# A change to a kernel

A Trainium2 kernel in raw Bass. Each change is traced through the code before it is run; then its result is given, and at the end why.

## The inputs

From the reference program:

~~~python
kernel_name = 'mk_cond_resid_d4_seqx_r8_2f5918'
~~~

The reference program's inputs, by name, type and shape:

~~~text
x: float32 [32, 32, 256]
itok_Bx257_0_4111: int32 [32, 257]
itok_B_37_3939: int32 [32]
itok_B_1_198: int32 [32]
itok_B_0_7: int32 [32]
fside_8xS_0: float32 [8, 32]
L0_cond_Wq: float32 [256, 256]
L0_cond_Wk: float32 [128, 256]
L0_cond_Wv: float32 [128, 256]
L0_cond_Wo: float32 [256, 256]
L0_cond_q_norm_scale: float32 [32]
L0_cond_k_norm_scale: float32 [32]
L0_cond_k_blocks: float32 [4112, 4, 16, 32]
L0_cond_v_blocks: float32 [4112, 4, 16, 32]
L1_cond_weights: float32 [200, 32, 32]
L2_cond_weights: float32 [8, 32, 32]
L3_cond_Wg: float32 [256, 1024]
L3_cond_Wu: float32 [256, 1024]
L3_cond_Wd: float32 [1024, 256]
L3_cond_Ag: float32 [8, 256, 16]
L3_cond_Bg: float32 [8, 16, 1024]
L3_cond_Au: float32 [8, 256, 16]
L3_cond_Bu: float32 [8, 16, 1024]
L3_cond_Ad: float32 [8, 1024, 16]
L3_cond_Bd: float32 [8, 16, 256]
~~~

## The kernel

This version passes the check below. Parts that the changes do not touch are left out, as marked.

~~~python
from contextlib import ExitStack
import concourse.bass as bass
import numpy as np
from concourse import mybir
F32 = mybir.dt.float32
F16 = mybir.dt.float16
F32R = mybir.dt.float32r
I32 = mybir.dt.int32
ALU = mybir.AluOpType
ACT = mybir.ActivationFunctionType
AX = mybir.AxisListType
P = 128
B, T, D = 32, 32, 256
H, G, HD = 8, 4, 32
GS = H // G
HALF = HD // 2
BLOCK, WINDOW = 16, 128
NBLK = 257
CACHE_BLOCKS = 16 * NBLK
GB = P // T
NG = B // GB
NPAIR = NG // 2
KD = D // P
SPAN = WINDOW + T
OLD = 9
SLOTS = 11
WIDTH = SLOTS * BLOCK
BT = 8
NT = B // BT
BK = BT * OLD
BP = BT * SLOTS
BACK = WINDOW // BLOCK
WS = 3
NW = B * WS
KV = 2 * G * HD
KH = G * HD
BELEMS = G * BLOCK * HD
NEW_ROWS = B * T
TILE_ROWS = BK * BLOCK
TILE_AT = B * T + TILE_ROWS * np.arange(B // BT)
FF = 1024
NF = FF // P
NR = 128
RANK = 16
SCALE = 256.0 ** -0.5
# ... lines 46 to 49 left out
PI_PARTS = (6.28125, 0.0019350051879882812, 3.019915981956753e-07)
# ... lines 51 to 53 left out
    at, where = 0, {}
# ... lines 55 to 64 left out
def tables():
    p = np.arange(P)
    a = np.zeros((P, C128_N), np.float32)
    def put(arr, where, name, v):
        lo, hi = where[name]
# ... lines 70 to 80 left out
    half = np.arange(HALF, dtype=np.float32) / np.float32(HALF)
# ... lines 82 to 104 left out
LOOP_ORDER = (
    [("kt", 0), "lora", "adapt", ("scores", 0), ("mask", 1), "gate0", ("den", 0), "up0", "gate1", "up1", "gate2", "up2",
     ("pt0", 0), "gate3", ("pt1", 0), "up3", ("pv", 0), "gate4", ("wo", 0), "up4", ("mix", 0), "gate5", "up5", ("kt", 1),
     "gate6", "up6", ("scores", 1), ("mask", 2), "gate7", ("den", 1), ("gather", 0), "up7", "down00", ("xt", 0), ("xf", 0),
# ... lines 109 to 115 stand in the diff
     ("high", "b1")])
FIRST_ORDER = (
# ... lines 118 to 128 left out
KHALF = NG // 2
VK_BANKS = (1, 2, 3, 4)
# ... lines 131 to 139 stand in the diff
    with ctx:
        def sb(name, shape, dt=F32):
            return ctx.enter_context(nc.sbuf_tensor(name, shape, dt))
        def share(*layers):
            sizes, made = [], []
            for layer in layers:
                with ExitStack() as inner:
                    made.append([inner.enter_context(nc.sbuf_tensor(name, shape, dt)) for name, shape, dt in layer])
                sizes.append(sum(-(-int(np.prod(shape[1:])) * (2 if dt == F16 else 4) // 32) * 8
                                 for _, shape, dt in layer))
            sb(f"place_of_{layers[0][0][0]}", [P, max(sizes)])
            return made
        def sem(name):
            return ctx.enter_context(nc.semaphore(name))
        table_rows = nc.dram_tensor("table_rows", (NEW_ROWS + NT * TILE_ROWS, KV), F32, kind="Internal").ap()
# ... lines 155 to 158 left out
        ones = sb("ones", [P, P])
        primer = sb("primer", [P, 3])
        def c1(name):
            return k128[:, C128[name][0]:C128[name][1]]
        def c9(name):
            return k96[:, C96[name][0]:C96[name][1]]
# ... lines 165 to 171 stand in the diff
            [("ad_raw", [P, NF * NR], F32)], [("ad_low", [P, NF * NR], F32R)])
        (a_raw,), (a_low,) = share([("a_raw", [P, 2 * KD * NR], F32)], [("a_low", [P, 2 * KD * NR], F32R)])
# ... lines 174 to 194 left out
        WEIGHTS = {"a": thirds((a_raw, a_high, a_low), slice(0, 2 * KD * NR)),
# ... lines 196 to 207 left out
        len_i = sb("len_i", [B, 2], I32)
        len_f = sb("len_f", [B, 2])
        bits = sb("bits", [B, 12], I32)
        cond_i = sb("cond_i", [B, 1], I32)
        subj_i = sb("subj_i", [B, 1], I32)
        subj_f = sb("subj_f", [B, 1])
        blk = sb("blk", [B, SLOTS])
        own_blk = sb("own_blk", [B, SLOTS, BT])
        wblk = sb("wblk", [B, B, WS])
        four_len = sb("four_len", [B, NG])
        diag_len = sb("diag_len", [B, B])
        diag_subj = sb("diag_subj", [B, B])
        scale_in_row = sb("scale_in_row", [1, 2, HD])
        scale_row = sb("scale_row", [1, 2, 2, HD])
        adapt = sb("adapt", [NR, B])
        thresh = sb("thresh", [P, B])
# ... lines 224 to 237 left out
        qscale = sb("qscale", [P, NG, 2 * GB])
# ... lines 239 to 241 left out
        blk_i = sb("blk_i", [BP, NT], I32)
        wblk_f = sb("wblk_f", [NW, 1])
        k_raw = early[:, 0:BELEMS]
        v_raw = early[:, BELEMS:2 * BELEMS]
# ... lines 246 to 249 left out
        written = sb("written", [NW, BLOCK])
        writes = sb("writes", [NW, BLOCK], F16)
        alive = sb("alive", [NW, BLOCK], F16)
        blk_diag = sb("blk_diag", [B, SLOTS, B])
        later_same = sb("later_same", [NW, NW], F16)
        same = sb("same", [NW, SLOTS, NT, BT], F16)
        moved_by = sb("moved_by", [B, WIDTH])
        rows = sb("rows", [B, WIDTH])
# ... lines 258 to 261 left out
        side_b = sb("side_b", [B, T])
        bias = sb("bias", [P, NG])
        R = range(2)
# ... lines 265 to 269 left out
        mask = (sb("mask0", [P, GB, SPAN]), mask1)
# ... lines 271 to 274 left out
        def twin(n):
            return int(n == 1)
        top = [sb(f"top{r}", [P, GB * 2]) for r in R]
        ntop = [sb(f"ntop{r}", [P, GB * 2]) for r in R]
        den = [sb(f"den{r}", [P, GB * 2]) for r in R]
# ... lines 280 to 303 left out
        psum = ctx.enter_context(nc.psum_tensor("bank", [P, 8, 512], F32))
        bank = [psum[:, n, :] for n in range(8)]
        lens_in = sem("lens_in")
        k32_in = sem("k32_in")
        k96_in = sem("k96_in")
        k128_in = sem("k128_in")
        masks_in = sem("masks_in")
        cond_in = sem("cond_in")
        subj_in = sem("subj_in")
        scale_in = sem("scale_in")
# ... lines 314 to 322 left out
        slot_ready = sem("slot_ready")
        slot_psum = sem("slot_psum")
        pos_ready = sem("pos_ready")
        pos_psum = sem("pos_psum")
        tab_in = sem("tab_in")
# ... lines 328 to 333 stand in the diff
        xt_psum = sem("xt_psum")
        xt_ready = sem("xt_ready")
        w_psum = sem("w_psum")
        w_ready = sem("w_ready")
        arg_ready = sem("arg_ready")
        sin_ready = sem("sin_ready")
        scale_ready = sem("scale_ready")
        scale_psum = sem("scale_psum")
        vk_psum = sem("vk_psum")
        v_ready = sem("v_ready")
        k_used = sem("k_used")
# ... lines 345 to 351 left out
        spread_ready = sem("spread_ready")
        qscale_psum = sem("qscale_psum")
        qscale_ready = sem("qscale_ready")
        qt_psum = sem("qt_psum")
        qt_ready = sem("qt_ready")
        later_ready = sem("later_ready")
        later_psum = sem("later_psum")
        alive_ready = sem("alive_ready")
# ... lines 360 to 365 left out
        place_ready = sem("place_ready")
# ... lines 367 to 373 left out
        mask_ready = sem("mask_ready")
        bias_psum = sem("bias_psum")
        bias_ready = sem("bias_ready")
# ... lines 377 to 422 left out
        def over(ap, axis, n):
            ap = ap.unsqueeze(axis)
            shape = list(ap.shape)
            shape[axis] = n
            return ap.broadcast_to(shape)
        LOW_BANKS, HIGH_BANKS = bank[0:4], bank[4:8]
# ... lines 429 to 433 left out
        def small(name, rows=P):
            at = SMALL[name]
            return psum[0:rows, at[0], at[1]:at[2]]
        blk_rows = psum[0:NW, 7, 0:NT * BP]
        wblk_rows = psum[0:NW, 7, NT * BP:NT * BP + NW]
        later_writes = small("later", NW)
# ... lines 440 to 443 left out
        def _(sp):
# ... lines 445 to 457 left out
            def scatter_rows(t):
                for raw, come, out_sem, at in ((k_raw, k_in, k_out, 0), (v_raw, v_in, v_out, KH)):
                    sp.wait_ge(come, 16 * (t + 1))
                    for g in range(G):
                        lo = int(TILE_AT[t])
                        sp.dma_start(table_rows[lo:lo + TILE_ROWS, at + g * HD:at + (g + 1) * HD].rearrange(
                            "(p o) d -> p o d", o=BLOCK),
                            raw[:, g * BLOCK * HD:(g + 1) * BLOCK * HD].rearrange("p (o d) -> p o d", d=HD)
                        ).then_inc(out_sem[t], 16)
            def new_rows(half):
                sp.wait_ge(v_ready, 2 * half + 2)
                sp.wait_ge(k_ready, half + 1)
                lo = half * NEW_ROWS // 2
                sp.dma_start(table_rows[lo:lo + NEW_ROWS // 2, :].rearrange("(g p) c -> p g c", p=P),
                             new_kv[:, 4 * half:4 * half + 4, :]).then_inc(new_out, 16)
            def mix_blocks():
                sp.wait_ge(mix_out, 32)
# ... lines 475 to 478 left out
                                     ).then_inc(mix_back, 16)
# ... lines 480 to 486 stand in the diff
            for n in range(2):
                sp.dma_start(mix_rows[n, :, :], mix_raw[:, n, :]).then_inc(mix_out, 16)
            for a, src in enumerate((Ag, Au)):
                for k in range(KD):
# ... lines 491 to 496 stand in the diff
            for a, src in enumerate((Bg, Bu)):
                sp.dma_start(b_raw[:, a * FF:(a + 1) * FF], src.rearrange("n r f -> (n r) f")).then_inc(w_in[f"b{a}"], 16)
# ... lines 499 to 504 left out
            sp.wait_ge(mixer_psum, 2)
# ... lines 506 to 509 left out
            sp.wait_ge(ssum_ready, SUMS)
# ... lines 511 to 513 left out
            sp.dma_start(bd_raw[:, :], Bd.rearrange("n r f -> (n r) f")).then_inc(w_in["bd"], 16)
            scatter_rows(3)
            def store(m):
                for r in R:
                    sp.wait_ge(y_ready, 2 * m + r + 1)
# ... lines 519 to 523 left out
            sp.wait_ge(y_out, 16 * NG)
        LOADS = {name: {"a": 2 * KD, "ad": NF}.get(name, 1) for name in SPLITS}
        @block.gpsimd
        def _(pool):
            pool.memset(ones[:, :], 1.0).then_inc(ones_set, 1)
            pool.memset(first_bd[:, :, :], 0.0).then_inc(zero_set, 1)
# ... lines 530 to 536 stand in the diff
            pool.wait_ge(blk_ready, 1)
            load_blocks(0)
            pool.wait_ge(cond_in, 16)
            pool.wait_ge(subj_in, 16)
            for n, (w, i) in enumerate(((w1, cond_i), (w2, subj_i))):
                pool.indirect_dma_start(mix_raw[:, n, :], None, w.rearrange("n c d -> n (c d)"),
# ... lines 543 to 553 stand in the diff
                seen = table_rows[0:NEW_ROWS + (t + 1) * TILE_ROWS, :]
# ... lines 555 to 561 left out
            def normalise(n, r):
                for half in range(2):
# ... lines 564 to 566 left out
                    scale = rden[r][:, 4 * half:4 * half + 4]
                    pool.tensor_tensor(v, v, over(scale, 2, P), ALU.mult).then_inc(prob_ready, 1)
                    pool.tensor_tensor(prob_near[twin(n)][:, :, s, :].rearrange("p c s i -> p s c i"),
                                       prob[twin(n)][:, s, :, P:SPAN],
                                       over(scale.rearrange("p (s c) -> p s c", c=2), 3, T),
                                       ALU.mult).then_inc(prob_ready, 1)
# ... lines 573 to 589 left out
        def _(act):
            act.dma_start(tab_i[:, :], table).then_inc(tab_in, 16)
            act.dma_start(k32[:, :], c32).then_inc(k32_in, 16)
            act.dma_start(xs[:, 0:4, :], x[0:16, :, :].rearrange("(g s) t d -> (s t) g d", s=GB)).then_inc(x_in[0], 16)
            for n, s in enumerate((ks, qs)):
                act.dma_start(scale_in_row[:, n, :], s.rearrange("(o d) -> o d", o=1)).then_inc(scale_in, 16)
            act.dma_start(subj_i[:, :], subj.rearrange("(b o) -> b o", o=1)).then_inc(subj_in, 16)
            act.dma_start(cond_i[:, :], cond.rearrange("(b o) -> b o", o=1)).then_inc(cond_in, 16)
            def take_xt(half, k):
                act.wait_ge(xt_psum, 2 * half + k + 1)
                act.copy(x_t[:, k, 4 * half:4 * half + 4, :].rearrange("p g t -> p (g t)"),
                         bank[1 + 2 * half + k][:, :]).then_inc(xt_ready, 1)
            act.wait_ge(ones_set, 1)
# ... lines 603 to 614 stand in the diff
                src = bank[VK_BANKS[i]][:, :].rearrange("p (t c) -> p t c", t=2)
                n = 2 * i % KHALF
                act.activation(sq[i // 2][:, n * KH:(n + 2) * KH].rearrange("p (t c) -> p t c", c=KH), src[:, :, KH:KV],
                               ACT.Square).then_inc(sq_ready, 1)
                act.copy(new_kv[:, 2 * i:2 * i + 2, KH:KV], src[:, :, 0:KH]).then_inc(v_ready, 1)
            def square_q(i):
                act.wait_ge(q_psum, i + 1)
                act.wait_ge(ssum_ready, i + 1)
                act.activation(sq[i % 2][:, :], bank[Q_BANKS[i]][:, :], ACT.Square).then_inc(sq_ready, 1)
            def root(at, lo, hi):
                act.wait_ge(meansq_ready, at)
                act.activation(rms[:, lo:hi], meansq[:, lo:hi], ACT.Sqrt).then_inc(rms_ready, 1)
            def take_qt(i):
                act.wait_ge(qt_psum, i + 1)
                src = bank[QT_BANKS[i]][:, :].rearrange("p (n s c) -> p (n s) c", n=2, s=GB)
                for c in range(2):
# ... lines 631 to 646 stand in the diff
            act.copy(w_o[:, :, :].rearrange("p h d -> p (h d)"), bank[7][:, :]).then_inc(w_ready, 1)
            act.wait_ge(bias_psum, 1)
            act.copy(bias[:, :], small("bias")).then_inc(bias_ready, 1)
# ... lines 650 to 654 left out
            def attention(stage, n, r, b, pair):
                first = isinstance(pair, int) and pair == 0
                if stage == "kt":
# ... lines 658 to 660 left out
                    act.copy(k_t[twin(n)][:, :, 0:P], b[0][:, :].rearrange("p (s i) -> p s i", s=GB)).then_inc(far_kt_ready, 1)
# ... lines 662 to 689 left out
            def ffn(piece, m):
# ... lines 691 to 693 left out
                if piece.startswith("up"):
                    f = int(piece[2:])
                    act.wait_ge(gu_psum, NF * m + f + 1)
                    act.activation(th[f % 3][:, :], FFN_BANKS[f % 3][:, 0:PAIR_TOK], ACT.Tanh,
                                   scale=0.5).then_inc(tanh_ready, 1)
# ... lines 699 to 705 left out
            def steps(order, m, pair):
                first_pair = order is START_ORDER
                for step in order:
# ... lines 709 to 712 left out
                    elif step[0] == "prod":
                        act.wait_ge(mixer_psum, step[1] + 1)
                        act.copy(mixer[:, 4 * step[1]:4 * step[1] + 4, :].rearrange("p g c -> p (g c)"),
                                 bank[MIX_BANKS[step[1]][1]][:, :]).then_inc(mixer_ready, 1)
# ... lines 717 to 726 left out
        def _(dve):
            count = [0]
            def then(ins):
                count[0] += 1
                ins.then_inc(vector_order, 1)
                dve.wait_ge(vector_order, count[0])
# ... lines 733 to 745 stand in the diff
            for k in range(7, -1, -1):
                width -= 1 << k
# ... lines 748 to 756 stand in the diff
            then(dve.scalar_tensor_tensor(angle[:, :, :], over(small("pos"), 2, HALF), c1("tok"),
                                          over(c1("freq"), 1, NG), ALU.add, ALU.mult))
            flat = angle[:, :, :].rearrange("p g f -> p (g f)")
            t1 = turn[:, :, :].rearrange("p g f -> p (g f)")
# ... lines 761 to 768 stand in the diff
            then(dve.tensor_scalar(wr_d[:, :], c9("off"), wr_off[:, 0:1], None, ALU.add))
            then(dve.tensor_scalar(wr_e[:, :], wr_d[:, :], c9("wrow"), None, ALU.add))
            then(dve.scalar_tensor_tensor(wr_f[:, :], wr_d[:, :], 0.0, wr_e[:, :], ALU.is_ge, ALU.mult))
            then(dve.scalar_tensor_tensor(written[:, :], wr_d[:, :], float(T - 1), wr_f[:, :], ALU.is_le, ALU.mult))
# ... lines 773 to 796 stand in the diff
                    last = dve.tensor_tensor(dst[:, n, :, :].rearrange("p g (a f) -> p g a f", a=2),
                                             over(trig[:, t, :, :], 2, 2),
                                             over(scale.rearrange("p (a f) -> p a f", a=2), 1, NG), ALU.mult)
                then(last)
            dve.wait_ge(scale_psum, 1)
# ... lines 802 to 807 stand in the diff
                    dve.tensor_tensor(dst_s[:, :, :, mine], src[:, :, :, other], over(rope_s[:, n, groups, mine], 2, nh),
                                      ALU.mult)
                return dve.tensor_tensor(dst_c, src, over(rope_c[:, n, groups, :], 2, nh), ALU.mult)
# ... lines 811 to 817 stand in the diff
                         slice(2 * i, 2 * i + 2), G).then_inc(k_used, 1)
# ... lines 819 to 826 left out
            def k_finish(j):
                lo, hi = 16 * j, 16 * (j + 1)
                sum_squares(j, 2 * j + 2, lo)
                mean_squares(j + 1, lo, hi)
                dve.wait_ge(k_used, 2 * j + 2)
# ... lines 832 to 834 left out
                then(dve.reciprocal(rstd[:, lo:hi], rms[:, lo:hi]))
# ... lines 836 to 843 stand in the diff
                              ALU.is_equal).then_inc(same_ready, 1)
# ... lines 845 to 848 left out
            dve.tensor_scalar(mix_raw[:, :, ::T + 1], mix_raw[:, :, ::T + 1], 1.0, None, ALU.add).then_inc(mix_eye, 1)
# ... lines 850 to 855 left out
            for k in (3, 2, 1, 0):
                width -= 1 << k
                last = dve.copy_predicated(rows[:, 0:width], over(bits[:, k], 1, width), rows[:, 1 << k:width + (1 << k)])
# ... lines 859 to 865 stand in the diff
                sum_squares(i, 4 + i + 1, NG * G + 16 * i)
            def q_rotate(i):
                dve.wait_ge(q_psum, NPAIR)
# ... lines 869 to 884 left out
            for c in range(2):
                for h in range(GS):
                    last = dve.tensor_tensor(q_spread[:, h, :, :, :, c].rearrange("p e n s -> p n s e"),
# ... lines 888 to 906 stand in the diff
                    dve.wait_ge(kt_psum, n + 1)
# ... lines 908 to 912 left out
                elif stage == "scores":
                    dve.wait_ge(mask_ready, n + 1)
# ... lines 915 to 927 left out
                elif stage == "den":
                    for half in range(2):
                        dve.wait_ge(exp_ready, 2 * n + half + 1)
                        q = slice(4 * half, 4 * half + 4)
                        dve.reciprocal(rden[r][:, q], den[r][:, q]).then_inc(rden_ready, 1)
# ... lines 933 to 949 left out
            def h_whole(m, f):
                b = FFN_BANKS[f % 3]
                at = NF * m + f + 1
# ... lines 953 to 992 left out
            def steps(order, m, pair):
                first_pair = order is START_ORDER
# ... lines 995 to 1000 stand in the diff
                    elif step[0] == "first":
                        dve.wait_ge(firstt_psum, step[1] + 1)
                        dve.tensor_copy(first_t[:, 4 * step[1]:4 * step[1] + 4, :].rearrange("p g c -> p (g c)"),
                                        bank[MIX_BANKS[step[1]][0]][:, :]).then_inc(firstt_ready, 1)
# ... lines 1005 to 1009 left out
            def take_low(name):
                dve.wait_ge(high_ready, SPLITS.index(name) + 1)
                raw, high, low = WEIGHTS[name]
                dve.tensor_tensor(low, raw, high.bitcast(F32), ALU.subtract).then_inc(split_ready, 1)
# ... lines 1014 to 1020 left out
        def _(pe):
            def keep_busy(times):
# ... lines 1023 to 1037 stand in the diff
                      ).then_inc(slot_psum, 1)
            pe.wait_ge(k128_in, 16)
# ... lines 1040 to 1044 left out
            for half in range(2):
                pe.wait_ge(x_in[half], 16)
                for k in range(KD):
                    for g in range(4):
# ... lines 1049 to 1056 stand in the diff
                        last = pe.matmul(bank[dst][:, t * D:(t + 1) * D], x_t[:, k, 2 * i + t, :], w_vkq[:, k, cols],
                                         start=(k == 0), stop=(k == KD - 1))
                last.then_inc(done, 1)
            def project_vk(i):
                pe.wait_ge(xt_ready, 2 + 2 * (i // 2))
                project(i, VK_BANKS[i], slice(0, KV), vk_psum)
# ... lines 1063 to 1072 stand in the diff
                        dst = bank[QT_BANKS[i]][:, n * GS * P:(n + 1) * GS * P].rearrange(
                            "p (s h t) -> p h s t", s=GB, h=GS)[:, h, :, :]
                        for k, part in enumerate((q_cos, q_sin)):
                            last = pe.matmul(dst, part[:, 2 * i + n, h * KH:(h + 1) * KH], ident, start=(k == 0),
                                             stop=(k == 1))
# ... lines 1078 to 1094 stand in the diff
                                        wq_raw[:, j, k * P:(k + 1) * P], ident)
            last.then_inc(w_psum, 1)
            pe.wait_ge(w_ready, 2)
            project_q(0)
            pe.wait_ge(alive_ready, 1)
            pe.wait_ge(same_ready, 1)
            for j in range(SLOTS):
                at = SMALL["rows"][1] + j * BLOCK
                last = pe.matmul(bank[0][0:B, at:at + BLOCK], same[:, j, :, :].rearrange("w t b -> w (t b)"), alive[:, :],
                                 start=True, stop=True)
# ... lines 1105 to 1111 stand in the diff
            for s in range(GB):
# ... lines 1113 to 1119 stand in the diff
                    last = pe.transpose(bank[7][:, h * D + a * P:h * D + (a + 1) * P], wo_raw[:, a, h, :], ident)
# ... lines 1121 to 1143 stand in the diff
                    pe.wait_ge(top_ready, 2)
                else:
# ... lines 1146 to 1157 left out
            def attention(stage, n, r, b, pair):
                first = isinstance(pair, int) and pair == 0
                if stage == "kt":
# ... lines 1161 to 1168 stand in the diff
                        pe.wait_ge(qt_ready, 3)
# ... lines 1170 to 1178 left out
                    pe.transpose(b[1][:, 0:P], near[r][:, 0:G * HD], ident).then_inc(kt_psum, 1)
                elif stage == "scores":
                    pe.wait_ge(far_kt_ready, n + 1)
                    pe.wait_ge(near_kt_ready, n + 1)
                    if first and r == 0:
# ... lines 1184 to 1190 stand in the diff
                            pe.wait_ge(mixer_ready, 2)
# ... lines 1192 to 1214 left out
                elif stage == "pv":
# ... lines 1216 to 1219 left out
                    for s in (1, 2, 3, 0):
                        if s == 0:
                            pe.wait_ge(pnear_ready, n + 1)
                        for g in range(G):
                            d = slice(g * HD, (g + 1) * HD)
                            pe.matmul(b[s][d, 0:2 * T], far[r][:, s, G * HD + g * HD:G * HD + (g + 1) * HD],
                                      p_far[r][:, s, g * 2 * T:(g + 1) * 2 * T], start=True, stop=False,
                                      tile_position=(0, g * HD))
                    for g in range(G):
                        d = slice(g * HD, (g + 1) * HD)
                        for s in range(GB):
                            i = slice(s * T, (s + 1) * T)
                            last = pe.matmul(b[s][d, 0:2 * T], near[r][i, G * HD + g * HD:G * HD + (g + 1) * HD],
                                             p_near[twin(n)][i, g * 2 * T:(g + 1) * 2 * T], start=False, stop=True,
                                             tile_position=(s * T, g * HD))
# ... lines 1235 to 1318 left out
            def steps(order, m, pair):
                first_pair = order is START_ORDER
# ... lines 1321 to 1326 stand in the diff
                        turn_first(step[1])
# ... lines 1328 to 1361 left out
~~~

## The check

Each version is built for the chip and then run in the instruction-level simulator with its race detector on. The run must end, and the outputs must be finite and agree with the reference within bounds. A version can fail by a data race, a semaphore race, a deadlock, NaN or inf, wrong values, a read of memory that it has not written, or a refusal by the build. The simulator fills memory that was never written with NaN and refuses most reads of bytes that still belong to an earlier tile.

## Change 1, to the kernel above

~~~diff
--- before.py
+++ after.py
@@ -109,7 +109,7 @@
      "down01", ("pt0", 1), "down10", ("pt1", 1), "down11", "down_lora0", ("pv", 1), ("gather", 1),
      "down_lora1", ("wo", 1), "tail0", ("mix", 1), "tail1", ("xt", 1), "tail2", ("xf", 1)])
 START_ORDER = (
-    [("mask", 0), ("kt", 0), ("scores", 0), ("mask", 1), ("kt", 1), ("den", 0), ("high", "a"), ("high", "g0"),
+    [("kt", 0), ("qscale", 0), ("scores", 0), ("mask", 1), ("kt", 1), ("den", 0), ("high", "a"), ("high", "g0"),
      ("scores", 1), ("first", 0), ("pt0", 0), ("prod", 0), ("pt1", 0), ("den", 1), ("gather", 0), ("load", 2), ("gather", 1),
      ("low", "a"), ("low", "g0"), ("pv", 0), ("pt0", 1), ("wo", 0), ("high", "b0"), ("pt1", 1), ("mix", 0), ("pv", 1),
      ("xt", 0), ("xf", 0), ("low", "b0"), ("wo", 1), ("high", "u0"), ("low", "u0"), ("mix", 1), ("xt", 1), ("xf", 1),
@@ -131,9 +131,9 @@
 Q_BANKS = (5, 6, 1, 2)
 QT_BANKS = (3, 4, 5, 6)
 MIX_BANKS = ((1, 1), (0, 2))
-SMALL = {"slots": (0, 0, NT), "writer": (0, 4, 8), "later": (0, 8, 24), "pos": (6, 0, NG), "lens": (6, 32, 64), "subj": (0, 64, 96),
-         "scale": (7, 352, 480), "rows": (0, 224, 224 + WIDTH), "place": (0, 400, 400 + B + NG), "bias": (0, 440, 448),
-         "qscale": (0, 448, 512)}
+SMALL = {"slots": (0, 0, NT), "writer": (0, 4, 8), "later": (0, 8, 24), "pos": (6, 0, NG), "lens": (6, 32, 64), "subj": (6, 64, 96),
+         "scale": (6, 128, 256), "rows": (0, 224, 224 + WIDTH), "place": (0, 400, 400 + B + NG), "bias": (7, 0, 8),
+         "qscale": (7, 64, 128)}
 def build(nc, x, table, lens, cond, subj, side, Wq, Wk, Wv, Wo, qs, ks, kb, vb, w1, w2,
           Wg, Wu, Wd, Ag, Bg, Au, Bu, Ad, Bd, c128, c96, c32, out):
     ctx = ExitStack()
@@ -165,7 +165,7 @@
         def c3(name):
             return k32[:, C32[name][0]:C32[name][1]]
         ident = c1("ident")
-        (gu_raw,), (gu_low,) = share([("gu_raw", [P, 2 * KD, FF], F32)], [("gu_low", [P, 2 * KD, FF], F32R)])
+        (v_laid,), (gu_raw,), (gu_low,) = share([("v_laid", [BK, BLOCK, KH], F32)], [("gu_raw", [P, 2 * KD, FF], F32)], [("gu_low", [P, 2 * KD, FF], F32R)])
         (b_raw,), (b_low,) = share([("b_raw", [NR, 2 * FF], F32)], [("b_low", [NR, 2 * FF], F32R)])
         (sq0, sq1), (ad_raw,), (ad_low,) = share(
             [("sq0", [P, KHALF * KH], F32), ("sq1", [P, KHALF * KH], F32)],
@@ -328,6 +328,7 @@
         blk_ready = sem("blk_ready")
         k_in = sem("k_in")
         v_in = sem("v_in")
+        v_turned = sem("v_turned")
         k_out = [sem(f"k_out{t}") for t in range(NT)]
         v_out = [sem(f"v_out{t}") for t in range(NT)]
         new_out = sem("new_out")
@@ -480,7 +481,17 @@
             def gate_up(name, src, a, c):
                 sp.dma_start(gu_raw[:, a * KD:(a + 1) * KD, c], src.rearrange("(k p) f -> p k f", p=P)[:, :, c]
                              ).then_inc(w_in[name], 16)
-            scatter_rows(0)
+            def first_rows():
+                lo = int(TILE_AT[0])
+                sp.wait_ge(k_in, 16)
+                for g in range(G):
+                    sp.dma_start(table_rows[lo:lo + TILE_ROWS, g * HD:(g + 1) * HD].rearrange("(p o) d -> p o d", o=BLOCK),
+                                 k_raw[:, g * BLOCK * HD:(g + 1) * BLOCK * HD].rearrange("p (o d) -> p o d", d=HD)
+                                 ).then_inc(k_out[0], 16)
+                sp.wait_ge(v_turned, 1)
+                sp.dma_start(table_rows[lo:lo + TILE_ROWS, KH:KV].rearrange("(p o) c -> p o c", o=BLOCK), v_laid[:, :, :]
+                             ).then_inc(v_out[0], 16)
+            first_rows()
             new_rows(0)
             new_rows(1)
             sp.wait_ge(mix_eye, 1)
@@ -491,6 +502,7 @@
                     at = (a * KD + k) * NR
                     sp.dma_start(a_raw[:, at:at + NR].rearrange("p (n r) -> p n r", r=RANK),
                                  src[:, k * P:(k + 1) * P, :].rearrange("n p r -> p n r")).then_inc(w_in["a"], 16)
+            sp.wait_ge(v_out[0], 16)
             gate_up("g0", Wg, 0, lower)
             sp.wait_ge(zero_set, 2)
             mix_blocks()
@@ -530,7 +542,9 @@
             pool.memset(second_bd[:, :, :], 0.0).then_inc(zero_set, 1)
             def load_blocks(t):
                 for dst, src, seen, done in ((k_raw, kb, k_out, k_in), (v_raw, vb, v_out, v_in)):
-                    if t:
+                    if t == 1 and done is v_in:
+                        pool.wait_ge(v_turned, 1)
+                    elif t:
                         pool.wait_ge(seen[t - 1], 16 * G)
                     pool.indirect_dma_start(dst, None, src.rearrange("n g o d -> n (g o d)"),
                                             bass.IndirectOffsetOnAxis(ap=blk_i[0:BK, t:t + 1], axis=0)).then_inc(done, 16)
@@ -543,11 +557,14 @@
                                         bass.IndirectOffsetOnAxis(ap=i[:, :], axis=0)).then_inc(mix_in, 16)
             pool.indirect_dma_start(side_b[:, :], None, side,
                                     bass.IndirectOffsetOnAxis(ap=subj_i[:, :], axis=0)).then_inc(side_in, 16)
+            pool.wait_ge(v_in, 16)
+            pool.tensor_copy(v_laid[:, :, :].rearrange("p o (g d) -> p o g d", g=G),
+                             v_raw.rearrange("p (g o d) -> p o g d", g=G, o=BLOCK)).then_inc(v_turned, 1)
             def prepare(n, r):
                 t = n // 2
                 pool.wait_ge(place_ready, 1)
                 pool.wait_ge(k_out[t], 16 * G)
-                pool.wait_ge(v_out[t], 16 * G)
+                pool.wait_ge(v_out[t], 16 * G if t else 16)
                 pool.wait_ge(new_out, 32)
                 if t:
                     pool.wait_ge(o_psum, n - 1)
@@ -603,12 +620,13 @@
             act.activation(primer[:, 0:1], ones[:, 0:1], ACT.Sin)
             act.wait_ge(w_psum, 1)
             act.copy(w_vkq[:, :, 0:KV], bank[5][:, :].rearrange("p (k c) -> p k c", k=KD)).then_inc(w_ready, 1)
-            for half in range(2):
-                for k in range(KD):
-                    take_xt(half, k)
+            take_xt(0, 0)
+            take_xt(0, 1)
             act.wait_ge(arg_ready, 1)
             act.activation(trig[:, :, :, :].rearrange("p a g f -> p (a g f)"),
                            rest[:, :, :, :].rearrange("p a g f -> p (a g f)"), ACT.Sin).then_inc(sin_ready, 1)
+            take_xt(1, 0)
+            take_xt(1, 1)
             act.activation(primer[:, 1:2], ones[:, 0:1], ACT.Sqrt)
             def take_vk(i):
                 act.wait_ge(vk_psum, i + 1)
@@ -631,16 +649,18 @@
                     last = act.mul(q_bd[:, 2 * i:2 * i + 2, :, c, :, :].rearrange("p n s h t -> p (n s) (h t)"), src,
                                    c1("pair")[:, c:c + 1])
                 last.then_inc(qt_ready, 1)
-            for i in range(4):
-                take_vk(i)
+            take_vk(0)
+            take_vk(1)
             root(1, 0, KHALF * G)
+            take_vk(2)
+            take_vk(3)
             act.wait_ge(w_psum, 2)
             for h in range(GS):
                 last = act.copy(w_vkq[:, :, KV + h * KH:KV + (h + 1) * KH].rearrange("p k (g d) -> p k g d", g=G),
                                 bank[6][:, :].rearrange("p (k g h d) -> p k g h d", k=KD, g=G, h=GS)[:, :, :, h, :])
             last.then_inc(w_ready, 1)
+            root(2, KHALF * G, NG * G)
             square_q(0)
-            root(2, KHALF * G, NG * G)
             for i in range(1, 4):
                 square_q(i)
             act.wait_ge(w_psum, 3)
@@ -733,13 +753,8 @@
             dve.memset(tab_f[:, 0:BACK], 0.0)
             dve.memset(tab_f[:, BACK + NBLK:], 0.0)
             dve.wait_ge(lens_in, 16)
-            for k in range(12):
+            for k in range(4, 12):
                 dve.tensor_scalar(bits[:, k:k + 1], len_i[:, 0:1], k, 1, ALU.logical_shift_right, ALU.bitwise_and)
-            then(dve.tensor_scalar(len_i[:, 1:2], len_i[:, 0:1], BLOCK - 1, None, ALU.bitwise_and))
-            then(dve.tensor_copy(len_f[:, 0:2], len_i[:, 0:2]))
-            dve.wait_ge(k32_in, 16)
-            dve.tensor_scalar(four_len[:, :], c3("four"), len_f[:, 0:1], None, ALU.mult)
-            dve.tensor_scalar(diag_len[:, :], c3("eye32"), len_f[:, 0:1], None, ALU.mult).then_inc(pos_ready, 1)
             dve.wait_ge(tab_in, 16)
             then(dve.tensor_copy(tab_f[:, BACK:BACK + NBLK], tab_i[:, :]))
             width = SLOTS + 255
@@ -748,9 +763,19 @@
                 then(dve.copy_predicated(tab_f[:, 0:width], over(bits[:, 4 + k], 1, width),
                                          tab_f[:, 1 << k:width + (1 << k)]))
             then(dve.tensor_copy(blk[:, :], tab_f[:, 0:SLOTS]))
-            dve.tensor_tensor(own_blk[:, :, :], over(blk[:, :], 2, BT), over(c3("eighth"), 1, SLOTS), ALU.mult)
+            dve.wait_ge(k32_in, 16)
+            dve.tensor_tensor(own_blk[:, :, :], over(blk[:, :], 2, BT), over(c3("eighth"), 1, SLOTS), ALU.mult
+                              ).then_inc(slot_ready, 1)
+            then(dve.tensor_scalar(len_i[:, 1:2], len_i[:, 0:1], BLOCK - 1, None, ALU.bitwise_and))
+            then(dve.tensor_copy(len_f[:, 0:2], len_i[:, 0:2]))
+            dve.tensor_scalar(four_len[:, :], c3("four"), len_f[:, 0:1], None, ALU.mult)
+            dve.tensor_scalar(diag_len[:, :], c3("eye32"), len_f[:, 0:1], None, ALU.mult).then_inc(pos_ready, 1)
+            dve.wait_ge(slot_psum, 1)
+            dve.tensor_copy(blk_i[:, :], small("slots", BP)).then_inc(blk_ready, 1)
             dve.tensor_tensor(wblk[:, :, :], over(blk[:, BACK:SLOTS], 1, B), over(c3("eye32"), 2, WS), ALU.mult
                               ).then_inc(slot_ready, 1)
+            for k in range(4):
+                dve.tensor_scalar(bits[:, k:k + 1], len_i[:, 0:1], k, 1, ALU.logical_shift_right, ALU.bitwise_and)
             dve.wait_ge(k128_in, 16)
             dve.wait_ge(pos_psum, 1)
             dve.tensor_scalar(thresh[:, :], small("lens"), -BIG, BIG * WINDOW, ALU.mult, ALU.add)
@@ -761,8 +786,20 @@
             r2 = rest[:, :, :, :].rearrange("p a g f -> p a (g f)")
             then(dve.tensor_scalar(t1, flat, 1.0 / TWO_PI, MAGIC, ALU.mult, ALU.add))
             then(dve.tensor_scalar(t1, t1, -MAGIC, None, ALU.add))
-            dve.wait_ge(slot_psum, 1)
-            dve.tensor_copy(blk_i[:, :], small("slots", BP)).then_inc(blk_ready, 1)
+            then(dve.scalar_tensor_tensor(r2[:, 0, :], t1, -PI_PARTS[0], flat, ALU.mult, ALU.add))
+            then(dve.scalar_tensor_tensor(r2[:, 0, :], t1, -PI_PARTS[1], r2[:, 0, :], ALU.mult, ALU.add))
+            then(dve.scalar_tensor_tensor(r2[:, 0, :], t1, -PI_PARTS[2], r2[:, 0, :], ALU.mult, ALU.add))
+            then(dve.tensor_scalar(r2[:, 0, :], r2[:, 0, :], 3.1415925, -3.1415925, ALU.min, ALU.max))
+            then(dve.scalar_tensor_tensor(r2[:, 1, :], r2[:, 0, :], -1.0, r2[:, 0, :], ALU.mult, ALU.max))
+            dve.tensor_scalar(r2[:, 1, :], r2[:, 1, :], -float(np.pi / 2), None, ALU.add).then_inc(arg_ready, 1)
+            dve.wait_ge(scale_in, 32)
+            then(dve.tensor_scalar(scale_row[:, 0, :, :], scale_in_row[:, :, :], -1.0, -1.0, ALU.mult, ALU.add))
+            dve.tensor_copy(scale_row[:, 1, :, 0:HALF], scale_row[:, 0, :, HALF:HD])
+            dve.tensor_scalar(scale_row[:, 1, :, HALF:HD], scale_row[:, 0, :, 0:HALF], -1.0, None, ALU.mult)
+            dve.wait_ge(subj_in, 16)
+            then(dve.tensor_copy(subj_f[:, :], subj_i[:, :]))
+            dve.tensor_scalar(diag_subj[:, :], c3("eye32"), subj_f[:, 0:1], None, ALU.mult).then_inc(scale_ready, 1)
+            dve.wait_ge(slot_psum, 2)
             then(dve.tensor_copy(wblk_f[:, :], small("writer", NW)[:, 0:1]))
             dve.wait_ge(k96_in, 16)
             then(dve.tensor_tensor(wr_off[:, :], c9("wslot"), small("writer", NW)[:, 3:4], ALU.subtract))
@@ -773,24 +810,8 @@
             dve.tensor_scalar(writes[:, :], written[:, :], 0.0, None, ALU.is_gt)
             dve.scalar_tensor_tensor(later_same[:, :], wblk_rows, wblk_f[:, 0:1], c9("later"), ALU.is_equal, ALU.mult
                                      ).then_inc(later_ready, 1)
-            then(dve.scalar_tensor_tensor(r2[:, 0, :], t1, -PI_PARTS[0], flat, ALU.mult, ALU.add))
-            then(dve.scalar_tensor_tensor(r2[:, 0, :], t1, -PI_PARTS[1], r2[:, 0, :], ALU.mult, ALU.add))
-            then(dve.scalar_tensor_tensor(r2[:, 0, :], t1, -PI_PARTS[2], r2[:, 0, :], ALU.mult, ALU.add))
-            then(dve.tensor_scalar(r2[:, 0, :], r2[:, 0, :], 3.1415925, -3.1415925, ALU.min, ALU.max))
-            then(dve.scalar_tensor_tensor(r2[:, 1, :], r2[:, 0, :], -1.0, r2[:, 0, :], ALU.mult, ALU.max))
-            dve.tensor_scalar(r2[:, 1, :], r2[:, 1, :], -float(np.pi / 2), None, ALU.add).then_inc(arg_ready, 1)
             dve.tensor_tensor(blk_diag[:, :, :], over(blk[:, :], 2, B), over(c3("eye32"), 1, SLOTS), ALU.mult
                               ).then_inc(bdiag_ready, 1)
-            dve.wait_ge(later_psum, 1)
-            dve.scalar_tensor_tensor(alive[:, :], later_writes, 0.0, written[:, :], ALU.is_equal, ALU.mult
-                                     ).then_inc(alive_ready, 1)
-            dve.wait_ge(scale_in, 32)
-            then(dve.tensor_scalar(scale_row[:, 0, :, :], scale_in_row[:, :, :], -1.0, -1.0, ALU.mult, ALU.add))
-            dve.tensor_copy(scale_row[:, 1, :, 0:HALF], scale_row[:, 0, :, HALF:HD])
-            dve.tensor_scalar(scale_row[:, 1, :, HALF:HD], scale_row[:, 0, :, 0:HALF], -1.0, None, ALU.mult)
-            dve.wait_ge(subj_in, 16)
-            then(dve.tensor_copy(subj_f[:, :], subj_i[:, :]))
-            dve.tensor_scalar(diag_subj[:, :], c3("eye32"), subj_f[:, 0:1], None, ALU.mult).then_inc(scale_ready, 1)
             def rope_table(n):
                 for a, (dst, t) in enumerate(((rope_c, 1), (rope_s, 0))):
                     scale = small("scale")[:, a * 2 * HD:(a + 1) * 2 * HD].rearrange("p (n d) -> p n d", n=2)[:, n, :]
@@ -802,6 +823,7 @@
             dve.wait_ge(sin_ready, 1)
             dve.tensor_scalar(adapt[:, :], small("subj"), c1("adapter"), None, ALU.is_equal)
             rope_table(0)
+            rope_table(1)
             def products(dst_s, dst_c, src, n, groups, nh):
                 for a in range(2):
                     mine, other = slice(a * HALF, (a + 1) * HALF), slice((1 - a) * HALF, (2 - a) * HALF)
@@ -811,7 +833,7 @@
             def by_head(ap, nh):
                 return ap.rearrange("p t (h d) -> p t h d", h=nh)
             def k_products(i):
-                dve.wait_ge(v_ready, i + 1)
+                dve.wait_ge(vk_psum, i + 1)
                 n = slice(2 * i % KHALF, 2 * i % KHALF + 2)
                 products(by_head(k_sin[i // 2][:, n, :], G), by_head(k_cos[i // 2][:, n, :], G),
                          by_head(bank[VK_BANKS[i]][:, :].rearrange("p (t c) -> p t c", t=2)[:, :, KH:KV], G), 0,
@@ -836,8 +858,20 @@
                 dve.tensor_tensor(by_head(new_kv[:, 4 * j:4 * j + 4, 0:KH], G), by_head(k_sin[j][:, :, :], G),
                                   over(rstd[:, lo:hi].rearrange("p (t h) -> p t h", h=G), 3, HD), ALU.mult
                                   ).then_inc(k_ready, 1)
+            dve.wait_ge(masks_in, 16)
+            def make_mask(n):
+                if n == 1:
+                    dve.wait_ge(qt_psum, NPAIR)
+                for s in range(GB):
+                    last = dve.scalar_tensor_tensor(mask[twin(n)][:, s, :], c1("posbig"), thresh[:, GB * n + s:GB * n + s + 1],
+                                                    c1("hide"), ALU.subtract, ALU.min)
+                last.then_inc(mask_ready, 1)
             k_products(0)
+            dve.wait_ge(later_psum, 1)
+            dve.scalar_tensor_tensor(alive[:, :], later_writes, 0.0, written[:, :], ALU.is_equal, ALU.mult
+                                     ).then_inc(alive_ready, 1)
             k_products(1)
+            make_mask(0)
             k_finish(0)
             dve.wait_ge(brow_psum, 1)
             dve.tensor_scalar(same[:, :, :, :].rearrange("w j t b -> w (j t b)"), blk_rows, wblk_f[:, 0:1], None,
@@ -859,7 +893,6 @@
                 if k:
                     then(last)
             last.then_inc(shift_ready, 1)
-            rope_table(1)
             dve.wait_ge(place_psum, 1)
             dve.tensor_copy(place_i[:, :], small("place")).then_inc(place_ready, 1)
             def q_sums(i):
@@ -888,19 +921,13 @@
                                              over(q_rstd[:, :, h, c, :], 2, GB),
                                              over(over(c1("sample"), 1, NG), 3, 2), ALU.mult)
             last.then_inc(spread_ready, 1)
-            dve.wait_ge(qscale_psum, 1)
-            dve.tensor_scalar(qscale[:, :, :].rearrange("p n j -> p (n j)"), small("qscale"), SCALE, None, ALU.mult
-                              ).then_inc(qscale_ready, 1)
-            dve.wait_ge(masks_in, 16)
+            def take_qscale():
+                dve.wait_ge(qscale_psum, 1)
+                dve.tensor_scalar(qscale[:, :, :].rearrange("p n j -> p (n j)"), small("qscale"), SCALE, None, ALU.mult
+                                  ).then_inc(qscale_ready, 1)
+                dve.wait_ge(qscale_ready, 1)
             def row(ap, n):
                 return ap[:, n, :]
-            def make_mask(n):
-                if n == 1:
-                    dve.wait_ge(qt_psum, NPAIR)
-                for s in range(GB):
-                    last = dve.scalar_tensor_tensor(mask[twin(n)][:, s, :], c1("posbig"), thresh[:, GB * n + s:GB * n + s + 1],
-                                                    c1("hide"), ALU.subtract, ALU.min)
-                last.then_inc(mask_ready, 1)
             def attention(stage, n, r, b, pair):
                 first = isinstance(pair, int) and pair == 0
                 if stage == "kt":
@@ -995,6 +1022,8 @@
                 for step in order:
                     if isinstance(step, str):
                         ffn(step, m)
+                    elif step[0] == "qscale":
+                        take_qscale()
                     elif step[0] == "mask":
                         if 2 * m + 2 + step[1] < NG:
                             make_mask(2 * m + 2 + step[1])
@@ -1023,15 +1052,17 @@
                 for _ in range(times):
                     pe.matmul(bank[5][:, 0:P], ones[:, :], ones[:, :], start=True, stop=True)
             pe.wait_ge(ones_set, 1)
-            keep_busy(6)
+            keep_busy(8)
             pe.wait_ge(k32_in, 16)
+            pe.wait_ge(slot_ready, 1)
+            pe.matmul(small("slots", BP), own_blk[:, :, :].rearrange("s j b -> s (j b)"), c3("tile"), start=True, stop=True
+                      ).then_inc(slot_psum, 1)
             pe.wait_ge(pos_ready, 1)
-            pe.matmul(small("writer", NW)[:, 2:4], c3("spread_writer"), len_f[:, 0:2], start=True, stop=True)
             pe.matmul(small("pos"), c3("spread_four"), four_len[:, :], start=True, stop=True)
             pe.matmul(small("lens"), ones[0:B, :], diag_len[:, :], start=True, stop=True).then_inc(pos_psum, 1)
-            keep_busy(5)
-            pe.wait_ge(slot_ready, 1)
-            pe.matmul(small("slots", BP), own_blk[:, :, :].rearrange("s j b -> s (j b)"), c3("tile"), start=True, stop=True)
+            pe.wait_ge(slot_ready, 2)
+            pe.wait_ge(blk_ready, 1)
+            pe.matmul(small("writer", NW)[:, 2:4], c3("spread_writer"), len_f[:, 0:2], start=True, stop=True)
             pe.matmul(small("writer", NW)[:, 0:2], wblk[:, :, :].rearrange("s w n -> s (w n)"), ones[0:B, 0:2],
                       start=True, stop=True)
             pe.matmul(wblk_rows, ones[0:B, 0:NW], wblk[:, :, :].rearrange("s w n -> s (w n)"), start=True, stop=True
@@ -1049,8 +1080,10 @@
                         last = pe.transpose(bank[1 + 2 * half + k][:, g * P:(g + 1) * P],
                                             xs[:, 4 * half + g, k * P:(k + 1) * P], ident)
                     last.then_inc(xt_psum, 1)
-            pe.wait_ge(later_ready, 1)
-            pe.matmul(later_writes, later_same[:, :], writes[:, :], start=True, stop=True).then_inc(later_psum, 1)
+            pe.wait_ge(scale_ready, 1)
+            pe.matmul(small("scale"), ones[0:1, :], scale_row[:, :, :, :].rearrange("p a n d -> p (a n d)"),
+                      start=True, stop=True)
+            pe.matmul(small("subj"), ones[0:B, :], diag_subj[:, :], start=True, stop=True).then_inc(scale_psum, 1)
             def project(i, dst, cols, done):
                 for t in range(2):
                     for k in range(KD):
@@ -1063,10 +1096,12 @@
             def project_q(i):
                 if i >= 2:
                     pe.wait_ge(k_used, i - 1)
+                    pe.wait_ge(v_ready, i - 1)
                 project(i, Q_BANKS[i], slice(KV, 512), q_psum)
             def turn_q(i):
                 if i == 0:
                     pe.wait_ge(k_used, 4)
+                    pe.wait_ge(v_ready, 4)
                 pe.wait_ge(q_used, i + 1)
                 for n in range(2):
                     for h in range(GS):
@@ -1078,17 +1113,16 @@
                 last.then_inc(qt_psum, 1)
             pe.wait_ge(w_ready, 1)
             project_vk(0)
+            pe.wait_ge(later_ready, 1)
+            pe.matmul(later_writes, later_same[:, :], writes[:, :], start=True, stop=True).then_inc(later_psum, 1)
             project_vk(1)
             pe.wait_ge(bdiag_ready, 1)
             pe.matmul(blk_rows, ones[0:B, 0:NW], blk_diag[:, :, :].rearrange("s j m -> s (j m)"), start=True, stop=True
                       ).then_inc(brow_psum, 1)
-            pe.wait_ge(scale_ready, 1)
-            pe.matmul(small("scale"), ones[0:1, :], scale_row[:, :, :, :].rearrange("p a n d -> p (a n d)"),
-                      start=True, stop=True)
-            pe.matmul(small("subj"), ones[0:B, :], diag_subj[:, :], start=True, stop=True).then_inc(scale_psum, 1)
             project_vk(2)
             project_vk(3)
             pe.wait_ge(wq_in, 16)
+            pe.wait_ge(k_used, 1)
             for k in range(KD):
                 for j in range(2):
                     last = pe.transpose(bank[6][:, (2 * k + j) * P:(2 * k + j + 1) * P],
@@ -1105,7 +1139,6 @@
             last.then_inc(rows_psum, 1)
             project_q(1)
             project_q(2)
-            project_q(3)
             pe.wait_ge(shift_ready, 1)
             at = SMALL["place"][1]
             pe.transpose(bank[0][:, at:at + B], rows[:, 0:P], ident[0:B, 0:B])
@@ -1113,7 +1146,7 @@
                 last = pe.matmul(bank[0][s * T:(s + 1) * T, at + B:at + B + NG], rows[:, P:SPAN],
                                  c3("group")[:, s * NG:(s + 1) * NG], start=True, stop=True, tile_position=(0, s * T))
             last.then_inc(place_psum, 1)
-            pe.wait_ge(place_ready, 1)
+            project_q(3)
             pe.wait_ge(wo_in, 64)
             for h in range(GS):
                 for a in range(2):
@@ -1121,23 +1154,25 @@
             last.then_inc(w_psum, 1)
             turn_q(0)
             pe.wait_ge(side_in, 16)
+            pe.wait_ge(w_ready, 3)
             at = SMALL["bias"][1]
             for s in range(GB):
-                last = pe.matmul(bank[0][s * T:(s + 1) * T, at:at + NG], side_b[:, :], c3("group")[:, s * NG:(s + 1) * NG],
+                last = pe.matmul(bank[7][s * T:(s + 1) * T, at:at + NG], side_b[:, :], c3("group")[:, s * NG:(s + 1) * NG],
                                  start=True, stop=True, tile_position=(0, s * T))
             last.then_inc(bias_psum, 1)
             turn_q(1)
             turn_q(2)
-            pe.wait_ge(spread_ready, 1)
-            pe.wait_ge(bias_ready, 1)
-            at = SMALL["qscale"][1:]
-            for q in range(2 * GS):
-                e, h = q // GS, q % GS
-                last = pe.matmul(bank[0][q * T:(q + 1) * T, at[0]:at[1]], c1("eye"),
-                                 q_spread[:, h, e, :, :, :].rearrange("p n s c -> p (n s c)"), start=True, stop=True,
-                                 tile_position=(0, q * T))
-            last.then_inc(qscale_psum, 1)
             turn_q(3)
+            def spread_qscale():
+                pe.wait_ge(spread_ready, 1)
+                pe.wait_ge(bias_ready, 1)
+                at = SMALL["qscale"][1:]
+                for q in range(2 * GS):
+                    e, h = q // GS, q % GS
+                    last = pe.matmul(bank[7][q * T:(q + 1) * T, at[0]:at[1]], c1("eye"),
+                                     q_spread[:, h, e, :, :, :].rearrange("p n s c -> p (n s c)"), start=True, stop=True,
+                                     tile_position=(0, q * T))
+                last.then_inc(qscale_psum, 1)
             def turn_first(half):
                 if half == 0:
                     pe.wait_ge(mix_back, 2 * GB * 16)
@@ -1161,8 +1196,6 @@
                     pe.wait_ge(kv_in[r], (pair + 1) * (GB + 1) * 16)
                     if first and r == 0:
                         pe.wait_ge(place_ready, 1)
-                        pe.wait_ge(bias_ready, 1)
-                        pe.wait_ge(qscale_ready, 1)
                         pe.wait_ge(sq_ready, 8)
                         pe.wait_ge(q_used, NPAIR)
                     elif first:
@@ -1184,7 +1217,7 @@
                         pe.wait_ge(qt_ready, 1)
                     elif first:
                         pe.wait_ge(qt_ready, NPAIR)
-                        pe.wait_ge(w_ready, 3)
+                        pe.wait_ge(qscale_ready, 1)
                     else:
                         pe.wait_ge(x3_ready, n)
                         if n == 2:
@@ -1321,6 +1354,8 @@
                 for step in order:
                     if isinstance(step, str):
                         ffn(step, m)
+                    elif step[0] == "qscale":
+                        spread_qscale()
                     elif step[0] == "use":
                         pe.wait_ge(split_ready, SPLITS.index(step[1]) + 1)
                     elif step[0] == "first":
~~~

### Trace

1. The diff, in order.
- START_ORDER: ("mask",0) goes, ("qscale",0) comes after ("kt",0).
- SMALL: subj and scale move to bank 6; bias and qscale to bank 7.
- `share`: `v_laid` [72,16,128] overlays gu_raw and gu_low. New semaphore `v_turned`.
- SP: `first_rows` replaces `scatter_rows(0)`; `v_out[0]` is waited before g0.
- Pool: `load_blocks(1)` waits `v_turned` for v; a tensor_copy fills `v_laid`; `prepare` wants 16 on `v_out[0]`.
- ACT: `take_xt`, `take_vk`, `root` reordered.
- DVE: block list first, then lengths, angles, scales, writers; both rope tables early; `k_products` waits `vk_psum` instead of `v_ready`; `make_mask(0)` and `take_qscale` move.
- PE: slots, writer, scale, later, place and qscale matmuls move; `v_ready` waits added.

2. `v_laid` takes 16·128·4 = 8192 bytes; gu_raw takes 4·1024·4 = 16384, so the place does not grow. Could g0 land on `v_laid` too soon? Pool writes after `pool.wait_ge(v_in, 16)`; the store follows `sp.wait_ge(v_turned, 1)`; `sp.wait_ge(v_out[0], 16)` precedes `gate_up("g0", ...)` on the same queue. No other gate_up use is printed.

3. Counts for tile 0: k makes four DMAs, so `k_out[0]` = 64 = 16·G. v makes one, so `v_out[0]` = 16, and `16 * G if t else 16` agrees. `load_blocks(1)` waits 64 on `k_out[0]` for k and `v_turned` for v; the copy has then read v_raw. For t = 2, `v_out[1]` gets four DMAs from `scatter_rows(1)`. The copy is SBUF to SBUF on GpSimd, 72 partitions with three free dims, and the store's (p o) c layout matches g·HD+d columns. Pool reaches it after blk, cond and subj waits, none of them fed by SP past `first_rows` in the printed lines. The call sites of `load_blocks(1)` are left out.

4. Slots. DVE writes bits 4..11, and the eight shifts read `bits[:, 4 + k]` for k = 7..0: exactly those. `own_blk` raises slot_ready to 1; PE writes bank 0 and raises slot_psum to 1. DVE raises pos_ready, then copies `blk_i`. PE meanwhile writes pos and lens in bank 6, then `pe.wait_ge(blk_ready, 1)` holds the writer matmul off bank 0. wblk gives slot_ready 2, wblk_rows gives slot_psum 2. Is there a cycle? DVE's wait on slot_psum 1 needs only slot_ready 1, and PE's slot_ready 2 needs only slot_psum 1. All increments of each semaphore come from one engine. bits 0..3 are written well before the rows shift.

5. Bank 6. DVE reads lens and pos before it raises scale_ready; PE writes scale and subj after that wait. DVE reads scale and subj in `adapt` and in both rope tables, all ahead of `k_products(0)`. The next bank 6 write, the wq transposes, has `pe.wait_ge(k_used, 1)`. That write is ordered after every read.

6. Waiting order around scale and later. PE waits scale_ready after the x transposes; DVE gets there from pos_psum and the scale and subj loads, without slot_psum 2. Then slot_psum 2 is already issued by PE, later_ready follows, and bdiag follows. ACT takes xt half 0, waits arg_ready, takes half 1; project_vk(2) waits xt_ready 4. `alive` waits later_psum, which PE issues after project_vk(0). `root(1)` waits `k_finish(0)`, which needs sq_ready 2 from `take_vk(0)` and `take_vk(1)`, now before it. `root(2)` needs k_finish(1), with sq_ready 4 already raised. No cycle here.

7. The v/k reads. Previously DVE read VK_BANKS[i] after `v_ready`, meaning after ACT's square and copy. Now `dve.wait_ge(vk_psum, i + 1)` lets DVE and ACT read bank 1 together for i = 0, likewise 2, 3 and 4. Both only read; the values do not depend on the order. The Trainium skill's PSUM page says that on silicon even two reads of one bank and quadrant by different engines raise a collision. Does the simulator's detector count reads against reads? The skill does not say. The code printed shows a related pattern: `q_rotate` waits only `q_psum`, and `kt` waits `sq_ready` 8 apart from `q_used`, which suggests ACT and DVE reads of the Q banks need not be ordered there; the deciding lines are left out. This stays the main risk.

8. Writers over those banks must now wait for both readers. project_q(2) writes bank 1 after `k_used` 1 and `v_ready` 1; project_q(3) bank 2 after 2 and 2; turn_q(0) bank 3 and turn_q(1) bank 4 after 4 and 4. new_kv columns are split: ACT writes KH:KV, DVE 0:KH. Every dropped implication of k_used is replaced by the added `v_ready` waits.

9. Bank 7. wblk_rows is read before bdiag_ready, blk_rows before same_ready, and PE waits both. The wo transposes come next; ACT copies them (w_ready 3), and `pe.wait_ge(w_ready, 3)` precedes bias. Qscale waits bias_ready. The second half's scores wait `qscale_ready`, so bank 7 is free; the dropped w_ready 3 wait is implied by the one ahead of bias.

10. Bank 0. With bias and qscale gone, the place read is the last one before attention, and `kt` keeps `place_ready`. The removed place_ready before wo also guarded bank 7: `rope_table(1)` read scale there after shift_ready, and now scale is in bank 6 and that read comes early.

11. Steps. DVE and PE each have a "qscale" branch in the same position. PE's kt no longer waits qscale_ready, so it reaches `spread_qscale`; DVE has raised spread_ready before its steps. DVE's own `dve.wait_ge(qscale_ready, 1)` follows the increment. On ACT and Pool the tails of the dispatch are left out; ("qscale", 0) has the form of the removed ("mask", 0). mask0 has its own buffer, and the masks_in wait moved up with `make_mask`, so mask_ready still counts 1, then 2.

12. Weighing: writes against reads are ordered in every printed place, and the counts match. The riskiest access is the unordered pair of reads of VK_BANKS by ACT and DVE; it changes no values, and bank reuse is closed by `pe.wait_ge(v_ready, i - 1)` and `pe.wait_ge(v_ready, 4)`. A bank conflict on reads would be the first failure if the detector counts them. The forecast is a pass, with that doubt.

Verdict before the run: it passes the check (chance of passing: 64 in 100).

### Result

The version failed with a data race.

~~~text
PsumBankConflict: PSUM bank conflict (core 0): DVE READ(bank) and the earlier Activation READ(bank) both use PSUM bank 1, partitions 0-31, and nothing orders them: the earlier instruction is Activation instruction #17 and engine DVE is only synchronized with Activation instructions through #12.
Prior Instruction I-442 : ACT TensorCopy out=[dt.float32@far_probs_set+128:[[2048, 128], [256, 2], [1, 128]]] in=[dt.float32@bank_set+512:[[4096, 128], [256, 2], [1, 128]]]  update:S[v_ready]++1
Current Instruction I-932 : DVE TensorTensor wait:S[vk_psum]>=1 out=[dt.float32@k_sin0_set:[[512, 128], [32, 8], [1, 16]]] in=[dt.float32@bank_set+656:[[4096, 128], [256, 2], [32, 4], [1, 16]], dt.float32@rope_s_set:[[512, 128], [32, 2], [0, 4], [1, 16]]] op=AluOpType.mult 
~~~

## Trying a fix

Step 7 found it. I-442, the `act.copy` of `take_vk(0)` that raises `v_ready`, and I-932, a multiply in `k_products(0)` waiting only `vk_psum` 1, both read bank 1. Restoring `v_ready, i + 1` orders all four VK banks.

~~~diff
--- before.py
+++ after.py
@@ -834,5 +834,5 @@
                 return ap.rearrange("p t (h d) -> p t h d", h=nh)
             def k_products(i):
-                dve.wait_ge(vk_psum, i + 1)
+                dve.wait_ge(v_ready, i + 1)
                 n = slice(2 * i % KHALF, 2 * i % KHALF + 2)
                 products(by_head(k_sin[i // 2][:, n, :], G), by_head(k_cos[i // 2][:, n, :], G),
~~~

The activation engine raises `v_ready` after its last read of each VK bank, so every product follows both of its reads. No cycle arises: `take_vk(0)` and `take_vk(1)` precede `root(1, ...)`, and `take_vk(2)` and `take_vk(3)` precede `root(2, ...)`. The added `v_ready` waits on the tensor engine become redundant but stay satisfiable. The main risk is a second fault behind this one, in the moved bank 7 work or in left-out lines. Chance of passing: 80 in 100.

The patched version passed the check.

The pass confirms that ordering VectorE behind `v_ready` clears the reported conflict and that no second fault shows in the check; the patched version was not run on a chip. The patch cures the fault. It gives up the overlap of ScalarE's and VectorE's reads of a VK bank, and the rest of the change stays. With `k_used` again implying `v_ready`, the `v_ready` waits in `project_q` and `turn_q` are redundant, as forecast.

## Why change 1 failed

The deciding rule is that of the Trainium skill's PSUM page: ScalarE and VectorE accessing one bank and quadrant at once collide, reads against reads included, even at disjoint columns. Before the change, `dve.wait_ge(v_ready, i + 1)` protected these lines: the increment sits on the later of ScalarE's two reads, and that engine's queue is strict FIFO.

If the reads overlap on a chip, the run completes with error 1004 and the colliding reads mostly return wrong data.

The trace in hindsight. Step 7 found the pair and kept it as the main risk, but held it harmless to the values: "Both only read; the values do not depend on the order." The PSUM page it cited says the opposite, that colliding readers mostly get wrong data. Step 7 left open whether the detector counts reads, and the forecast then bet that it does not; that page counts reads on the chip, which was reason to bet the other way.

The supporting pattern was also unsound. `q_rotate` waiting only `q_psum` does not show an unordered read: VectorE's `sum_squares(i, 4 + i + 1, ...)` is passed counts 5 to 8. `sq_ready` gets four increments from `take_vk` and four from `square_q`, so those calls likely wait for ScalarE's Q squares. The body of `sum_squares` and the calls of `q_rotate` are left out, so the printed lines do not settle that order either way. TensorE's `sq_ready` 8 wait guards TensorE alone and says nothing of ScalarE against VectorE.

Step 12 repeats "it changes no values". Step 8 is right that the added `v_ready` waits protect TensorE's bank reuse, but they order nothing between ScalarE and VectorE.

To carry over. When a change removes a wait between two engines that access the same PSUM bank and quadrant, look for another wait that orders them. Without one, treat the pair as a conflict, even if both only read and even at disjoint columns.
